# A change to a kernel

A Trainium2 kernel in raw Bass. Each change is traced through the code before it is run; then its result is given, and at the end why.

## The inputs

The reference program's inputs, by name, type and shape:

~~~text
x: float32 [4, 256, 128]
ctx_1024: float32 [4, 256, 128]
mask_BxSxS2_ik0: int32 [4, 256, 256]
L0_xattn_w_q: float32 [128, 128]
L0_xattn_w_k: float32 [128, 128]
L0_xattn_w_v: float32 [128, 128]
L0_xattn_w_o: float32 [128, 128]
L0_xattn_b_o: float32 [128]
L0_ffn_gate_w: float32 [32, 128]
L0_ffn_gate_bias: float32 [32]
L0_ffn_expert_gate: float32 [32, 64, 128]
L0_ffn_expert_up: float32 [32, 64, 128]
L0_ffn_expert_down: float32 [32, 128, 64]
L0_ffn_shared_gate: float32 [128, 128]
L0_ffn_shared_up: float32 [128, 128]
L0_ffn_shared_down: float32 [128, 128]
~~~

## The kernel

This version passes the check below. Parts that the changes do not touch are left out, as marked.

~~~python
from contextlib import ExitStack
import numpy as np
import concourse.bass as bass
from concourse import mybir
F32 = mybir.dt.float32
F32R = mybir.dt.float32r
BF16 = mybir.dt.bfloat16
I32 = mybir.dt.int32
ALU = mybir.AluOpType
ACT = mybir.ActivationFunctionType
AX = mybir.AxisListType
P = 128
B, S, D = 4, 256, 128
H, DK = 16, 8
T = B * S
NC = T // P
QC = S // P
PAIRS = H // 2
PARTS = 3
BLOCKS = 6
STACK = BLOCKS * DK
STACKM = STACK + PARTS
HALFP = P // 2
VW = 32
VSLOT = VW // 2
E, I = 32, 64
NG, GE = 4, 8
TOPK = 8
FF = E * I + 2 * I
NI = FF // P
HALF = T // 2
HC = HALF // P
MASKED = -float(2**30)
QSCALE = float(1.0 / np.sqrt(np.float32(DK)))
EPS = 1e-5
ROUTED_SCALING = 2.5
FILL = -3.0e38
TAKEN = 3.0e38
PART_RING = 4
WB_RING = 3
LAG = 3
PIECES = 4
AHEAD = 12
KSPANS = [(0, S), (S, S), (2 * S, 2 * S)]
QSPANS = [(b * S, S) for b in range(B)]
def build(nc, x, ctxT, wqT, wkT, wvT, woT, bo, maskq, maskT, gwT, gbias, wgT, wuT, wdT,
          ident, identb, ones, qk_dram, m_dram, w_dram, outT):
    with ExitStack() as ctx:
        def sb(name, shape, dt):
            return ctx.enter_context(nc.sbuf_tensor(name, shape, dt))
        def sb_twice(first, then):
            with ExitStack() as early:
                before = [early.enter_context(nc.sbuf_tensor(*t)) for t in first]
            return before, [sb(*t) for t in then]
        def psum(name, shape, dt=F32):
            return ctx.enter_context(nc.psum_tensor(name, shape, dt))
        def sem(name):
            return ctx.enter_context(nc.semaphore(name))
        x_sb = sb("x_sb", [P, NC, D], F32)
        xb_sb = x_sb
        bo_sb = sb("bo_sb", [P, D], F32)
        wo_sb = sb("wo_sb", [P, P], F32)
        id_sb = sb("id_sb", [P, P], F32)
        idb_sb = sb("idb_sb", [P, P], BF16)
        m_sb = sb("m_sb", [P, 2, B, QC, S], I32)
        mq_sb, mt_sb = m_sb[:, 0], m_sb[:, 1]
        biasq = sb("biasq", [P, B, QC, S], BF16)
        biast = sb("biast", [P, B, QC, S], BF16)
        top_bias = sb("top_bias", [P, NC], F32)
        any_key = sb("any_key", [P, NC], F32)
        stats = sb("stats", [P, NC, 6], F32)
        mean_var = sb("mean_var", [P, NC, 2], F32)
        vareps = sb("vareps", [P, NC], F32)
        rstd = sb("rstd", [P, NC], F32)
        rs = sb("rs", [P, NC], F32)
        minus_half = sb("minus_half", [P, NC], F32)
        xn = sb("xn", [P, NC, D], F32)
        xnT = sb("xnT", [P, T], F32)
        stack = sb("stack", [P, PAIRS, 2, T], BF16)
        vs = sb("vs", [P, NC, H, VW], F32)
        def vs_of(u):
            return vs[:, :, :, :].rearrange("p c (g u j) w -> p (c g) u j w", u=2, j=4)[:, :, u]
        sums = sb("sums", [P, 2, QC, S], F32)
        top = sb("top", [P, B, QC, H], F32)
        top_rest = sb("top_rest", [P, QC, H], F32)
        ntop = sb("ntop", [P, QC, PARTS, H], BF16)
        ntopT = sb("ntopT", [PARTS * H, 2, S], BF16)
        (prob,), (gate, gu, hid, hidh, hidl) = sb_twice(
            [("prob", [P, 4, 2, QC, S], F32)],
            [("gate", [P, 3, HALF], F32), ("gu", [P, 2, HALF], F32), ("hid", [P, 3, HALF], F32),
             ("hidh", [P, PART_RING, HALF], F32R), ("hidl", [P, PART_RING, HALF], F32R)])
        (ctxT_sb, qp, kp, rest_q, rest_k, wq_sb, wk_sb, wv_sb), (wdh, wdl, eneg, wfin) = sb_twice(
            [("ctxT_sb", [P, T], F32), ("qp", [P, PARTS, T], BF16), ("kp", [P, PARTS, T], BF16),
             ("rest_q", [P, 2, S], F32), ("rest_k", [P, HALF], F32),
             ("wq_sb", [P, P], F32), ("wk_sb", [P, P], F32), ("wv_sb", [P, P], F32)],
            [("wdh", [P, NI, D], F32R), ("wdl", [P, NI, D], F32R), ("eneg", [P, T], F32),
             ("wfin", [P, HC, E], F32)])
        oT = sb("oT", [P, 2, S], F32)
        zinv = sb("zinv", [P, QC, H // 2], F32)
        o_sb = sb("o_sb", [P, NC, D], F32)
        onT = sb("onT", [P, S], F32)
        stats2 = sb("stats2", [P, NC, 6], F32)
        mean_var2 = sb("mean_var2", [P, NC, 2], F32)
        vareps2 = sb("vareps2", [P, NC], F32)
        rstd2 = sb("rstd2", [P, NC], F32)
        xn2 = xn
        x1 = xnT[:, :].rearrange("p (c d) -> p c d", d=D)
        xh = sb("xh", [P, T], F32R)
        xl = sb("xl", [P, T], F32R)
        gw_sb = sb("gw_sb", [P, E], F32)
        gwh = sb("gwh", [P, E], F32R)
        gwl = sb("gwl", [P, E], F32R)
        gb_sb = sb("gb_sb", [P, E], F32)
        w_sb = sb("w_sb", [P, FF], F32)
        wgh = sb("wgh", [P, FF], F32R)
        wgl = sb("wgl", [P, FF], F32R)
        wuh = sb("wuh", [P, FF], F32R)
        wul = sb("wul", [P, FF], F32R)
# ... lines 119 to 136 left out
        yT = x_sb[:, :, :].rearrange("p c d -> p (c d)")
        s_ps = psum("s_ps", [P, 4, 512])
        t_ps = psum("t_ps", [P, 2, 512])
        o_ps = psum("o_ps", [P, 512])
        m_ps = psum("m_ps", [P, 512])
        m_psb = m_ps[:, :].bitcast(BF16)
        d_xrest, d_ctxrest = sem("loaded_x_rest"), sem("loaded_ctx_rest")
        d_x, d_wq, d_wk, d_wv, d_wo = (sem(f"loaded_{n}") for n in ("x", "wq", "wk", "wv", "wo"))
        d_ctx, d_id, d_idb, d_bo = (sem(f"loaded_{n}") for n in ("ctx", "ident", "identb", "bo"))
        d_mq = [sem(f"loaded_maskq{b}") for b in range(B)]
        d_mt = [sem(f"loaded_maskT{b}") for b in range(B)]
        d_gw, d_gb, d_wg, d_wu, d_wd, d_ones = (sem(f"loaded_{n}") for n in ("gw", "gb", "wg", "wu", "wd", "ones"))
        q_out = [sem(f"q_parts_in_dram{b}") for b in range(B)]
        k_out = [sem(f"k_parts_in_dram{i}") for i in range(len(KSPANS))]
        stack_in = [sem(f"stacks_loaded{b}") for b in range(B)]
        m_out = [sem(f"maxima_in_dram{b}") for b in range(B)]
        m_in = [sem(f"maxima_loaded{b}") for b in range(B)]
        pool_set = sem("pool_set")
        bo_added = sem("bo_added")
        biasq_ready = sem("biasq_ready")
        biast_ready = sem("biast_ready")
        var_ready = sem("var_ready")
        rstd_ready = sem("rstd_ready")
        xn_ready = sem("xn_ready")
        xnT_ps = sem("xnT_ps")
        xnT_ready = sem("xnT_ready")
        k_ps, q_ps = sem("k_ps"), sem("q_ps")
        k_high, q_high = sem("k_high"), sem("q_high")
        k_rest, q_rest = sem("k_rest"), sem("q_rest")
        k_low, q_low = sem("k_low"), sem("q_low")
        v_ps = sem("v_ps")
        v_ready = sem("v_ready")
        dve_step = sem("dve_step")
        s_ready = sem("s_ready")
        top_ready = sem("top_ready")
        ntop_ready = sem("ntop_ready")
        ntopT_ready = sem("ntopT_ready")
        t_ready = sem("t_ready")
        p_ready = sem("p_ready")
        pv_done = sem("pv_done")
        oT_ready = sem("oT_ready")
        m_written = sem("m_written")
        m_read = sem("m_read")
        o_ready = sem("o_ready")
        onT_ready = sem("onT_ready")
        x1_ready = sem("x1_ready")
        var2_ready = sem("var2_ready")
        rstd2_ready = sem("rstd2_ready")
        xn2_ready = sem("xn2_ready")
        xh_ready, xl_ready = sem("xh_ready"), sem("xl_ready")
        w_rounded = sem("w_rounded")
        w_split = sem("w_split")
        gw_split = sem("gw_split")
        eneg_ready = sem("eneg_ready")
        wfin_ready = sem("wfin_ready")
        w_rows_ready = sem("w_rows_ready")
        w_out = [sem(f"routing_in_dram{f}") for f in range(2)]
        wb_in = [sem(f"routing_loaded{n}") for n in range(WB_RING)]
        g_ready, u_ready = sem("g_ready"), sem("u_ready")
        gate_ready = sem("gate_ready")
        gu_ready = sem("gu_ready")
        hid_ready, hidh_ready, hidl_ready = sem("hid_ready"), sem("hidh_ready"), sem("hidl_ready")
        wd_split = sem("wd_split")
        down_done = sem("down_done")
        yT_ready = sem("yT_ready")
        stored = sem("stored")
        uses = [("xnT", 0), ("xnT", 1), ("ntop", 0), ("xnT", 2), ("xnT", 3)]
        for b in range(B):
            if b == B - 1:
                uses += [("eneg", 0)]
            if b >= 1:
                uses += [("o", b - 1, 1), ("on", b - 1), ("proj", b - 1)]
            if b + 1 < B:
                uses += [("ntop", b + 1)]
            uses += [("o", b, 0)]
            if b == B - 1:
                uses += [("wT", 0)]
            if b >= 1:
                uses += [("xn2T", b - 1), ("logit", b - 1)]
        uses += [("o", B - 1, 1), ("on", B - 1), ("proj", B - 1), ("xn2T", B - 1), ("logit", B - 1),
                 ("eneg", 1), ("wT", 1)]
        def use(*key):
            return uses.index(tuple(key))
        pair_col = [(b, p) for b in range(B) for p in range(PAIRS)]
        NP = len(pair_col)
        def chunk_of(k):
            f, i = divmod(k, NI)
            c = (i - f) % NI
            return f, c, (f * (NI - 1) + c if c < NI - 1 else None)
        LAST = NP - AHEAD
        def t_bank(n, j):
            place = (n - LAST) % 3 if n >= LAST else 2
            return t_ps[:, j, :] if place == 2 else s_ps[:, 2 * place + j, :]
        def gu_bank(r, k):
            return s_ps[:, 2 * r + k % 3, :] if k % 3 < 2 else t_ps[:, r, :]
        step_of = {chunk_of(k)[2]: k for k in range(2 * NI)}
        def span_of(b):
            return min(b, len(KSPANS) - 1)
        def k_place(i):
            return t_ps[:, 0, 0:KSPANS[i][1]]
        def q_place(b):
            return t_ps[:, 0 if b == B - 1 else 1, 0:S]
        block = ctx.enter_context(nc.Block())
        @block.sync
        def _(sp):
            xv = x.rearrange("(c p) d -> p c d", p=P)
            sp.dma_start(x_sb[:, 0:QC, :], xv[:, 0:QC, :]).then_inc(d_x, 16)
            sp.dma_start(mq_sb[:, 0, :, :], maskq[0].rearrange("(c p) k -> p c k", p=P)).then_inc(d_mq[0], 16)
            sp.dma_start(wk_sb[:, :], wkT).then_inc(d_wk, 16)
            sp.dma_start(ctxT_sb[:, 0:S], ctxT[:, 0:S]).then_inc(d_ctx, 16)
            sp.dma_start(id_sb[:, :], ident).then_inc(d_id, 16)
            sp.dma_start(wq_sb[:, :], wqT).then_inc(d_wq, 16)
            sp.dma_start(x_sb[:, QC:NC, :], xv[:, QC:NC, :]).then_inc(d_xrest, 16)
            def to_dram(which, parts, span, part, count, block, times, out):
                t0, n = span
                src = parts[:, part:part + count, t0:t0 + n]
                if times > 1:
                    src = src.broadcast_to([P, times, n])
                sp.dma_start(qk_dram[block:block + count * times, :, which, t0:t0 + n].rearrange("c r t -> r c t"),
                             src).then_inc(out, 16)
            def k_to_dram(i):
                sp.wait_ge(k_low, i + 1)
                for block, count in ((0, 3), (3, 2), (5, 1)):
                    to_dram(1, kp, KSPANS[i], 0, count, block, 1, k_out[i])
            def q_to_dram(i):
                sp.wait_ge(q_high, 2 * i + 1)
                to_dram(0, qp, QSPANS[i], 0, 1, 0, 3, q_out[i])
                sp.wait_ge(q_high, 2 * i + 2)
                to_dram(0, qp, QSPANS[i], 1, 1, 3, 2, q_out[i])
                sp.wait_ge(q_low, i + 1)
                to_dram(0, qp, QSPANS[i], 2, 1, 5, 1, q_out[i])
            def stacks_back(b):
                t0, n = QSPANS[b]
                sp.wait_ge(k_out[span_of(b)], 48)
                sp.wait_ge(q_out[b], 48)
                src = qk_dram.rearrange("c (d j p) w t -> j (c d) (p w) t", d=DK, j=2)
                for j in range(2):
                    sp.dma_start(stack[HALFP * j:HALFP * j + STACK, :, :, t0:t0 + n].rearrange("r p w t -> r (p w) t"),
                                 src[j, :, :, t0:t0 + n]).then_inc(stack_in[b], 16)
            sp.dma_start(wv_sb[:, :], wvT).then_inc(d_wv, 16)
            sp.dma_start(idb_sb[:, :], identb).then_inc(d_idb, 16)
            k_to_dram(0)
            sp.dma_start(ctxT_sb[:, S:T], ctxT[:, S:T]).then_inc(d_ctxrest, 16)
            sp.dma_start(mq_sb[:, 1, :, :], maskq[1].rearrange("(c p) k -> p c k", p=P)).then_inc(d_mq[1], 16)
            q_to_dram(0)
            stacks_back(0)
            k_to_dram(1)
            q_to_dram(1)
            stacks_back(1)
            for b in range(B):
                sp.wait_ge(ntopT_ready, b + 1)
                sp.dma_start(m_dram[b], ntopT[:, b % 2, :]).then_inc(m_out[b], 16)
                sp.wait_ge(m_out[b], 16)
                src = m_dram[b].rearrange("(c p j) t -> j c p t", c=PARTS, j=2)
# ... lines 291 to 298 left out
            def store(f):
                sp.wait_ge(yT_ready, f + 1)
                sp.dma_start(outT[:, f * HALF:(f + 1) * HALF], yT[:, f * HALF:(f + 1) * HALF]).then_inc(stored, 16)
# ... lines 302 to 356 left out
            def rstd2_step(b):
                pool.wait_ge(var2_ready, b + 1)
                cs = slice(QC * b, QC * b + QC)
                nc.gpsimd.tensor_tensor(rstd2[:, cs], vareps2[:, cs], minus_half[:, cs], ALU.pow).then_inc(rstd2_ready, 1)
# ... lines 361 to 383 left out
        def _(pe):
            def m_use(*key):
                n = use(*key)
                if n:
                    pe.wait_ge(m_read, n)
            def k_proj(i):
                t0, n = KSPANS[i]
                if i:
                    pe.wait_ge(d_ctxrest, 16)
                    pe.wait_ge(k_rest, i)
                nc.tensor.matmul(k_place(i), wk_sb[:, :], ctxT_sb[:, t0:t0 + n],
                                 start=True, stop=True).then_inc(k_ps, 1)
            def x_transposes(i):
                t0, n = QSPANS[i]
                m_use("xnT", i)
                pe.wait_ge(xn_ready, (t0 + n) // P)
                for c in range(n // P):
                    last = nc.tensor.transpose(m_ps[:, c * P:(c + 1) * P], xn[:, t0 // P + c, :], id_sb[:, :])
                last.then_inc(m_written, 1)
            def q_proj(i):
                t0, n = QSPANS[i]
                pe.wait_ge(xnT_ready, i + 1)
                if i == B - 1:
                    pe.wait_ge(k_rest, len(KSPANS))
                elif i:
                    pe.wait_ge(q_rest, i)
                nc.tensor.matmul(q_place(i), wq_sb[:, :], xnT[:, t0:t0 + n],
                                 start=True, stop=True).then_inc(q_ps, 1)
            def keep_warm(count):
                pe.wait_ge(v_ready, 4)
                for _ in range(count):
                    nc.tensor.matmul(o_ps[:, :], idb_sb[:, :], biasq[:, 0, :, :], start=True, stop=True)
            def v_proj(i):
                pe.wait_ge(v_ready if i else d_wv, 2 * i if i else 16)
                for c in range(4):
                    last = nc.tensor.matmul(o_ps[:, c * P:(c + 1) * P],
                                            ctxT_sb[:, (4 * i + c) * P:(4 * i + c + 1) * P], wv_sb[:, :],
                                            start=True, stop=True)
                last.then_inc(v_ps, 1)
            def scores(n):
# ... lines 424 to 428 left out
                if p == 0:
                    pe.wait_ge(biasq_ready, b + 1)
                    pe.wait_ge(stack_in[b], 32)
                heads = 2 if n < AHEAD else 1
                for j in range(heads):
                    nc.tensor.matmul(s_ps[:, r + j, :], idb_sb[:, :], biasq[:, b, :, :],
# ... lines 435 to 443 left out
            def scores_t(n):
# ... lines 445 to 453 left out
                def mask(j):
                    if n >= LAST + 2:
                        pe.wait_ge(p_ready, 2 * (n - 3) + j + 1)
                    elif n >= LAST:
                        pe.wait_ge(top_ready, n - LAST + NP - 1)
                    elif n >= 1:
                        pe.wait_ge(p_ready, 2 * (n - 1) + j + 1)
                    nc.tensor.matmul(t_bank(n, j), idb_sb[:, :], biast[:, b, :, :],
                                     start=True, stop=False, skip_group_check=True)
                def product(j, c):
                    rows = slice(HALFP * j, HALFP * j + STACKM)
                    return nc.tensor.matmul(t_bank(n, j)[:, c * S:(c + 1) * S],
                                            stack[rows, p, 1, t0 + c * P:t0 + (c + 1) * P],
                                            stack[rows, p, 0, t0:t0 + S],
                                            start=False, stop=True, skip_group_check=True)
                if n + AHEAD < NP:
                    mask(0)
                    mask(1)
# ... lines 472 to 480 left out
            def pv(q):
                b, g, u = q // 4, q // 2 % 2, q % 2
                pe.wait_ge(p_ready, 4 * q + 4)
                if q == 0:
                    pe.wait_ge(v_ready, 4)
                    pe.wait_ge(pool_set, 2)
                if b >= 1 and u == 0:
                    pe.wait_ge(oT_ready, 2 * (b - 1) + g + 1)
                for c in range(QC):
                    for j in range(4):
                        n = 2 * q + j // 2
                        last = nc.tensor.matmul(o_ps[VW * j:VW * (j + 1), g * S:(g + 1) * S],
                                                vs[:, QC * b + c, 8 * g + 4 * u + j, :],
                                                prob[:, n % 4, j % 2, c, :],
                                                start=(u == 0 and c == 0), stop=(u == 1 and c == QC - 1),
                                                skip_group_check=True)
                last.then_inc(pv_done, 1)
            def ntop_transpose(b):
                m_use("ntop", b)
                pe.wait_ge(ntop_ready, b + 1)
                for c in range(QC):
                    last = nc.tensor.transpose(m_psb[0:PARTS * H, c * P:(c + 1) * P], ntop[:, c, :, :], idb_sb[:, :])
                last.then_inc(m_written, 1)
            def o_transpose(b, half):
                m_use("o", b, half)
                pe.wait_ge(oT_ready, 2 * b + half + 1)
                for c in range(QC):
                    last = nc.tensor.transpose(m_ps[:, c * P:(c + 1) * P], oT[:, half, c * P:(c + 1) * P], id_sb[:, :])
                last.then_inc(m_written, 1)
            def on_transpose(b):
                m_use("on", b)
                pe.wait_ge(o_ready, 2 * b + 2)
                for c in range(QC):
                    last = nc.tensor.transpose(m_ps[:, c * P:(c + 1) * P], o_sb[:, QC * b + c, :], id_sb[:, :])
                last.then_inc(m_written, 1)
            def out_proj(b):
                m_use("proj", b)
                pe.wait_ge(onT_ready, b + 1)
                if b == 0:
                    pe.wait_ge(d_wo, 16)
                for c in range(QC):
                    last = nc.tensor.matmul(m_ps[:, c * P:(c + 1) * P], onT[:, c * P:(c + 1) * P], wo_sb[:, :],
                                            start=True, stop=True)
                last.then_inc(m_written, 1)
            def xn2_transpose(b):
                m_use("xn2T", b)
                pe.wait_ge(xn2_ready, b + 1)
                for c in range(QC):
                    last = nc.tensor.transpose(m_ps[:, c * P:(c + 1) * P], xn2[:, QC * b + c, :], id_sb[:, :])
                last.then_inc(m_written, 1)
            def logits(b):
                m_use("logit", b)
                pe.wait_ge(xl_ready, b + 1)
                if b == 0:
                    pe.wait_ge(gw_split, 2)
                t = slice(b * S, (b + 1) * S)
                out = m_ps[0:E, 0:S]
                nc.tensor.matmul(out, gwh[:, :], xh[:, t], start=True, stop=False)
                nc.tensor.matmul(out, gwh[:, :], xl[:, t], start=False, stop=False)
                nc.tensor.matmul(out, gwl[:, :], xh[:, t], start=False, stop=True).then_inc(m_written, 1)
            def eneg_transpose(f):
                m_use("eneg", f)
                pe.wait_ge(eneg_ready, 2 * f + 2)
                for c in range(HC):
                    last = nc.tensor.transpose(m_ps[:, c * E:(c + 1) * E],
                                               eneg[0:E, (HC * f + c) * P:(HC * f + c + 1) * P], id_sb[0:E, 0:E])
                last.then_inc(m_written, 1)
            def w_transpose(f):
                m_use("wT", f)
                pe.wait_ge(wfin_ready, f + 1)
                for c in range(HC):
                    last = nc.tensor.transpose(m_ps[0:E, c * P:(c + 1) * P], wfin[:, c, :], id_sb[:, :])
                last.then_inc(m_written, 1)
            def y_bank(f):
                return o_ps if f == 0 else m_ps
            def residual(f):
                if f == 0:
                    pe.wait_ge(oT_ready, 2 * B)
                else:
                    m_use("wT", 1)
                    pe.wait_ge(m_read, use("wT", 1) + 1)
                pe.wait_ge(x1_ready, 2 * f + 2)
                for c in range(HC):
                    nc.tensor.matmul(y_bank(f)[:, c * P:(c + 1) * P], x1[:, HC * f + c, :], id_sb[:, :],
                                     start=(c == 0), stop=False, skip_group_check=True)
            def gate_up(k):
                f, c, _ = chunk_of(k)
                t = slice(f * HALF, (f + 1) * HALF)
                w = slice(c * P, (c + 1) * P)
                if k % NI == 0:
                    pe.wait_ge(xl_ready, 2 * f + 2)
                if k == 0:
                    pe.wait_ge(w_split, 2)
                if k < 3:
                    pe.wait_ge(p_ready, (2 * (NP - 2) + 1, 2 * (NP - 1), 2 * NP)[k])
                for r, (hi, lo, ready, free) in enumerate(((wgh, wgl, g_ready, gate_ready),
                                                           (wuh, wul, u_ready, gu_ready))):
                    if k >= 3:
                        pe.wait_ge(free, k - 2)
                    out = gu_bank(r, k)
                    nc.tensor.matmul(out, hi[:, w], xh[:, t], start=True, stop=False)
                    nc.tensor.matmul(out, hi[:, w], xl[:, t], start=False, stop=False)
                    nc.tensor.matmul(out, lo[:, w], xh[:, t], start=False, stop=True).then_inc(ready, 1)
            def down(k):
                f, c, _ = chunk_of(k)
                pe.wait_ge(hidh_ready, k + 1)
                if k == 0:
                    pe.wait_ge(wd_split, PIECES + 1)
                out, h, l = y_bank(f)[:, :], hidh[:, k % PART_RING, :], hidl[:, k % PART_RING, :]
                nc.tensor.matmul(out, wdh[:, c, :], h, start=False, stop=False, skip_group_check=True)
                nc.tensor.matmul(out, wdl[:, c, :], h, start=False, stop=False, skip_group_check=True)
                pe.wait_ge(hidl_ready, k + 1)
                nc.tensor.matmul(out, wdh[:, c, :], l, start=False, stop=(k % NI == NI - 1),
                                 skip_group_check=True).then_inc(down_done, 1)
            pe.wait_ge(d_wk, 16)
            pe.wait_ge(d_ctx, 16)
            k_proj(0)
            pe.wait_ge(d_id, 16)
            x_transposes(0)
            pe.wait_ge(d_wq, 16)
            q_proj(0)
            k_proj(1)
            v_proj(0)
            x_transposes(1)
            k_proj(2)
            q_proj(1)
            pe.wait_ge(d_idb, 16)
            for n in range(AHEAD):
                scores(n)
                if n == PAIRS + 1:
                    ntop_transpose(0)
                    v_proj(1)
                    x_transposes(2)
                    q_proj(2)
                if n == PAIRS + 2:
                    keep_warm(12)
                    x_transposes(3)
                    keep_warm(4)
                    q_proj(3)
            for n in range(NP):
                b, p = pair_col[n]
                if n >= 1 and n + AHEAD < NP:
                    scores(n + AHEAD)
                scores_t(n)
                if n == 0:
                    scores(AHEAD)
                if n >= 2 and n % 2 == 0:
                    pv(n // 2 - 1)
                if (b, p) == (B - 1, 0):
                    eneg_transpose(0)
                if b >= 1 and p == 1:
                    o_transpose(b - 1, 1)
                if b >= 1 and p == 2:
                    on_transpose(b - 1)
                if b >= 1 and p == 3:
                    out_proj(b - 1)
                if p == 4 and b + 1 < B:
                    ntop_transpose(b + 1)
                if p == 5:
                    o_transpose(b, 0)
                if (b, p) == (B - 1, 6):
                    w_transpose(0)
                if b >= 1 and p == 6:
                    xn2_transpose(b - 1)
                if b >= 1 and p == 7:
                    logits(b - 1)
            gate_up(0)
            pv(NP // 2 - 1)
            gate_up(1)
            residual(0)
            o_transpose(B - 1, 1)
            steps = {2: lambda: on_transpose(B - 1), 3: lambda: out_proj(B - 1),
                     6: lambda: xn2_transpose(B - 1), 7: lambda: logits(B - 1), 8: lambda: eneg_transpose(1),
                     NI - 1: lambda: w_transpose(1), NI: lambda: residual(1)}
            for k in range(2, 2 * NI + LAG):
                if k < 2 * NI:
                    gate_up(k)
                if k >= LAG:
                    down(k - LAG)
                if k in steps:
                    steps[k]()
        @block.scalar
        def _(act):
            def high_part(i, ps, place, span, parts, high, scale):
                t0, n = span
                act.wait_ge(ps, i + 1)
                nc.scalar.activation(parts[:, 0, t0:t0 + n], place, ACT.Copy, scale=scale).then_inc(high, 1)
            def mid_part(i, span, parts, high, rest_ready, rest):
                t0, n = span
                act.wait_ge(rest_ready, i + 1)
                nc.scalar.activation(parts[:, 1, t0:t0 + n], rest[:, 0:n], ACT.Copy).then_inc(high, 1)
            def v_copy(i):
                act.wait_ge(v_ps, i + 1)
                for u in range(2):
                    src = o_ps[:, :].rearrange("p (c u j d) -> p c u j d", u=2, j=4, d=DK)[:, :, u]
                    nc.scalar.activation(vs_of(u)[:, 8 * i:8 * i + 8, :, u * VSLOT:u * VSLOT + DK], src,
                                         ACT.Copy).then_inc(v_ready, 1)
            def xnT_copy(i):
                t0, n = QSPANS[i]
                act.wait_ge(m_written, use("xnT", i) + 1)
                nc.scalar.activation(xnT[:, t0:t0 + n], m_ps[:, 0:n], ACT.Copy).then_inc(m_read, 1)
                act.wait_ge(m_read, use("xnT", i) + 1)
                act.sem_inc(xnT_ready, 1)
            def ntopT_copy(b):
                act.wait_ge(m_written, use("ntop", b) + 1)
                if b >= 2:
                    act.wait_ge(m_out[b - 2], 16)
                nc.scalar.activation(ntopT[:, b % 2, :], m_psb[0:PARTS * H, 0:S], ACT.Copy).then_inc(m_read, 1)
                act.wait_ge(m_read, use("ntop", b) + 1)
                act.sem_inc(ntopT_ready, 1)
            def exp(n):
                if n >= 4:
                    act.wait_ge(pv_done, (n - 4) // 2 + 1)
                for j in range(2):
                    act.wait_ge(t_ready, 2 * n + j + 1)
                    nc.scalar.activation(prob[:, n % 4, j, :, :].rearrange("p c q -> p (c q)"), t_bank(n, j),
                                         ACT.Exp).then_inc(p_ready, 1)
            def oT_copy(h):
                act.wait_ge(pv_done, 2 * h + 2)
                if h >= 2:
                    act.wait_ge(m_written, use("o", h // 2 - 1, h % 2) + 1)
                nc.scalar.activation(oT[:, h % 2, :], o_ps[:, h % 2 * S:(h % 2 + 1) * S], ACT.Copy).then_inc(oT_ready, 1)
            def onT_copy(b):
                act.wait_ge(m_written, use("on", b) + 1)
                nc.scalar.activation(onT[:, :], m_ps[:, 0:S], ACT.Copy).then_inc(m_read, 1)
                act.wait_ge(m_read, use("on", b) + 1)
                act.sem_inc(onT_ready, 1)
            def xh_copy(b):
                act.wait_ge(m_written, use("xn2T", b) + 1)
                nc.scalar.activation(xh[:, b * S:(b + 1) * S], m_ps[:, 0:S], ACT.Copy).then_inc(xh_ready, 1)
            def eneg_step(b):
                act.wait_ge(m_written, use("logit", b) + 1)
                nc.scalar.activation(eneg[0:E, b * S:(b + 1) * S], m_ps[0:E, 0:S], ACT.Exp, scale=-1.0).then_inc(m_read, 1)
                act.wait_ge(m_read, use("logit", b) + 1)
                act.sem_inc(eneg_ready, 1)
            def w_rows_copy(f):
                act.wait_ge(m_written, use("wT", f) + 1)
                nc.scalar.activation(w_rows[0:E, f * HALF:(f + 1) * HALF], m_ps[0:E, 0:HALF], ACT.Copy).then_inc(m_read, 1)
                act.wait_ge(m_read, use("wT", f) + 1)
                act.sem_inc(w_rows_ready, 1)
            def w_high(r, i):
                if i == 0:
                    act.wait_ge((d_wg, d_wu)[r], 16)
                c = slice(i * FF // PIECES, (i + 1) * FF // PIECES)
                nc.scalar.activation((wgh, wuh)[r][:, c], w_sb[:, c], ACT.Copy).then_inc(w_rounded, 1)
            def silu(k):
                act.wait_ge(g_ready, k + 1)
                if k >= 3:
                    act.wait_ge(gu_ready, k - 2)
                nc.scalar.activation(gate[:, k % 3, :], gu_bank(0, k), ACT.Silu).then_inc(gate_ready, 1)
            def hidden_high(k):
                act.wait_ge(hid_ready, k + 1)
                if k >= PART_RING:
                    act.wait_ge(down_done, k - PART_RING + 1)
                nc.scalar.activation(hidh[:, k % PART_RING, :], hid[:, k % 3, :], ACT.Copy).then_inc(hidh_ready, 1)
            def wd_high(i):
                if i == 0:
                    for out in q_out + k_out:
                        act.wait_ge(out, 48)
                    act.wait_ge(v_ps, 2)
                    act.wait_ge(d_wd, 16)
                c = slice(i * FF // PIECES, (i + 1) * FF // PIECES)
                nc.scalar.activation(wdh[:, :, :].rearrange("p c d -> p (c d)")[:, c],
                                     wd_sb[:, :, :].rearrange("p c d -> p (c d)")[:, c], ACT.Copy).then_inc(wd_split, 1)
            def y_copy(f):
                act.wait_ge(down_done, (f + 1) * NI)
                bank = o_ps if f == 0 else m_ps
                nc.scalar.activation(yT[:, f * HALF:(f + 1) * HALF], bank[:, :], ACT.Copy).then_inc(yT_ready, 1)
            def k_high_part(i):
                high_part(i, k_ps, k_place(i), KSPANS[i], kp, k_high, 1.0)
            def k_mid_part(i):
                mid_part(i, KSPANS[i], kp, k_high, k_rest, rest_k)
            def q_high_part(i):
                high_part(i, q_ps, q_place(i), QSPANS[i], qp, q_high, QSCALE)
            def q_mid_part(i):
                mid_part(i, QSPANS[i], qp, q_high, q_rest, rest_q[:, i % 2, :])
            for i in range(2):
                k_high_part(i)
                k_mid_part(i)
                xnT_copy(i)
                q_high_part(i)
                q_mid_part(i)
            v_copy(0)
            k_high_part(2)
            act.wait_ge(stack_in[0], 32)
            for b in range(2, B):
                act.dma_start(mq_sb[:, b, :, :], maskq[b].rearrange("(c p) k -> p c k", p=P)).then_inc(d_mq[b], 16)
            for b in range(B):
                act.dma_start(mt_sb[:, b, :, :], maskT[b].rearrange("(c p) k -> p c k", p=P)).then_inc(d_mt[b], 16)
            for j in range(2):
                act.dma_start(stack[HALFP * j + STACK:HALFP * j + STACKM, :, 1, :],
                              ones.rearrange("c (p t) -> c p t", p=PAIRS)).then_inc(d_ones, 16)
            ntopT_copy(0)
            v_copy(1)
            xnT_copy(2)
            k_mid_part(2)
            q_high_part(2)
            q_mid_part(2)
            xnT_copy(3)
            q_high_part(3)
            q_mid_part(3)
            for n in range(NP):
                b, p = pair_col[n]
                exp(n)
                if n >= 4 and n % 4 == 0:
                    oT_copy(n // 4 - 1)
                if 2 <= n < 2 + PIECES:
                    w_high(0, n - 2)
                if 12 <= n < 12 + PIECES:
                    w_high(1, n - 12)
                if 16 <= n < 16 + PIECES:
                    wd_high(n - 16)
                if b >= 1 and p == 2:
                    onT_copy(b - 1)
                if p == 4 and b + 1 < B:
                    ntopT_copy(b + 1)
                if (b, p) == (B - 1, 6):
                    w_rows_copy(0)
                if b >= 1 and p == 6:
                    xh_copy(b - 1)
                if b >= 1 and p == 7:
                    eneg_step(b - 1)
            silu(0)
            oT_copy(NP // 4 - 1)
            steps = {2: lambda: onT_copy(B - 1), 6: lambda: xh_copy(B - 1), 7: lambda: eneg_step(B - 1),
                     NI - 1: lambda: w_rows_copy(1)}
            steps[NI + LAG] = lambda: y_copy(0)
            for k in range(1, 2 * NI + 1):
                if k < 2 * NI:
                    silu(k)
                hidden_high(k - 1)
                if k in steps:
                    steps[k]()
            y_copy(1)
        @block.vector
        def _(dve):
            chain = [0]
            def link(ins):
                chain[0] += 1
                ins.then_inc(dve_step, 1)
                dve.wait_ge(dve_step, chain[0])
            def bias_q(b):
                dve.wait_ge(d_mq[b], 16)
                link(nc.vector.tensor_scalar(biasq[:, b, :, :], mq_sb[:, b, :, :], 0.0, MASKED,
                                             ALU.is_equal, ALU.mult))
                dve.sem_inc(biasq_ready, 1)
            def keys_left(b):
                if b >= 2:
                    dve.wait_ge(biasq_ready, b + 1)
                cs = slice(QC * b, QC * b + QC)
                link(nc.vector.tensor_reduce(top_bias[:, cs], biasq[:, b, :, :], AX.X, ALU.max))
                link(nc.vector.tensor_scalar(any_key[:, cs], top_bias[:, cs], MASKED, None, ALU.is_gt))
            def moments(a, e, src, st, mv, ve, ready):
                for c in range(a, e):
                    last = nc.vector.bn_stats(st[:, c, :], src[:, c, :])
                link(last)
                for c in range(a, e):
                    last = nc.vector.bn_aggr(mv[:, c, :], st[:, c, :])
                link(last)
                nc.vector.tensor_scalar(ve[:, a:e], mv[:, a:e, 1], EPS, None, ALU.add).then_inc(ready, 1)
            def normalise(i):
                a, e = QSPANS[i][0] // P, sum(QSPANS[i]) // P
                dve.wait_ge(rstd_ready, min(i, 1) + 1)
                link(nc.vector.tensor_tensor(rs[:, a:e], rstd[:, a:e], any_key[:, a:e], ALU.mult))
                for c in range(a, e):
                    nc.vector.tensor_scalar(xn[:, c, :], x_sb[:, c, :], mean_var[:, c, 0:1], rs[:, c:c + 1],
                                            ALU.subtract, ALU.mult).then_inc(xn_ready, 1)
            def rest_step(i, place, span, parts, high, rest_ready, rest, scale):
                t0, n = span
                dve.wait_ge(high, 2 * i + 1)
                nc.vector.scalar_tensor_tensor(out=rest[:, 0:n], in0=place, scalar=scale,
                                               in1=parts[:, 0, t0:t0 + n], op0=ALU.mult,
                                               op1=ALU.subtract).then_inc(rest_ready, 1)
            def low_step(i, span, parts, high, rest_ready, rest, low):
                t0, n = span
                dve.wait_ge(high, 2 * i + 2)
                dve.wait_ge(rest_ready, i + 1)
                nc.vector.tensor_tensor(parts[:, 2, t0:t0 + n], rest[:, 0:n], parts[:, 1, t0:t0 + n],
                                        ALU.subtract).then_inc(low, 1)
            def row_max(n):
                b, p = pair_col[n]
                r = 2 * (n % 2)
                dve.wait_ge(s_ready, n + 1)
                if n >= AHEAD:
                    dve.wait_ge(top_ready, n - 1)
                    for c in range(QC):
                        nc.vector.tensor_tensor_reduce(
                            sums[:, n % 2, c, :], s_ps[:, r + 1, c * S:(c + 1) * S], biasq[:, b, c, :], 1.0, -3.0e38,
                            ALU.add, ALU.max, top[:, b, c, 2 * p + 1:2 * p + 2])
                    nc.vector.tensor_reduce(top[:, b, :, 2 * p],
                                            s_ps[:, r, :].rearrange("q (c k) -> q c k", c=QC),
                                            AX.X, ALU.max).then_inc(top_ready, 1)
                    return
                nc.vector.tensor_reduce(top[:, b, :, 2 * p:2 * p + 2].rearrange("q c j -> q j c"),
                                        s_ps[:, r:r + 2, :].rearrange("q j (c k) -> q j c k", c=QC),
                                        AX.X, ALU.max).then_inc(top_ready, 1)
            def minus_top(b):
                dve.wait_ge(top_ready, PAIRS * (b + 1))
                if b >= 1:
                    dve.wait_ge(m_written, use("ntop", b - 1) + 1)
                link(nc.vector.tensor_scalar(ntop[:, :, 0, :], top[:, b, :, :], -1.0, None, ALU.mult))
                link(nc.vector.scalar_tensor_tensor(out=top_rest[:, :, :], in0=top[:, b, :, :], scalar=-1.0,
                                                    in1=ntop[:, :, 0, :], op0=ALU.mult, op1=ALU.subtract))
                link(nc.vector.tensor_copy(ntop[:, :, 1, :], top_rest[:, :, :]))
                nc.vector.tensor_tensor(ntop[:, :, 2, :], top_rest[:, :, :], ntop[:, :, 1, :],
                                        ALU.subtract).then_inc(ntop_ready, 1)
            def divide(b, half):
                n = use("o", b, half)
                dve.wait_ge(m_written, n + 1)
                src = m_ps[:, 0:S].rearrange("q (c h w) -> q c h w", c=QC, w=VSLOT)
                link(nc.vector.reciprocal(zinv[:, :, :], src[:, :, :, DK]))
                dst = o_sb[:, QC * b:QC * b + QC, half * D // 2:(half + 1) * D // 2]
                link(nc.vector.tensor_tensor(dst.rearrange("q c (h d) -> q c h d", d=DK), src[:, :, :, 0:DK],
                                             zinv[:, :, :].unsqueeze(3).broadcast_to([P, QC, H // 2, DK]), ALU.mult))
                dve.sem_inc(m_read, 1)
                dve.sem_inc(o_ready, 1)
            def x1_add(b):
                dve.wait_ge(m_written, use("proj", b) + 1)
                if b == 0:
                    dve.wait_ge(bo_added, 1)
                cs = slice(QC * b, QC * b + QC)
                link(nc.vector.tensor_tensor(x1[:, cs, :], m_ps[:, 0:S].rearrange("p (c d) -> p c d", c=QC),
                                             xb_sb[:, cs, :], ALU.add))
                dve.sem_inc(m_read, 1)
                dve.sem_inc(x1_ready, 1)
            def x1_moments(b):
                moments(QC * b, QC * b + QC, x1, stats2, mean_var2, vareps2, var2_ready)
            def normalise2(b):
                dve.wait_ge(rstd2_ready, b + 1)
                for c in range(QC * b, QC * b + QC):
                    last = nc.vector.tensor_scalar(xn2[:, c, :], x1[:, c, :], mean_var2[:, c, 0:1],
                                                   rstd2[:, c:c + 1], ALU.subtract, ALU.mult)
                last.then_inc(xn2_ready, 1)
            def xl_step(b):
                dve.wait_ge(xh_ready, b + 1)
                t = slice(b * S, (b + 1) * S)
                link(nc.vector.tensor_tensor(xl[:, t], m_ps[:, 0:S], xh[:, t].bitcast(F32), ALU.subtract))
                dve.sem_inc(m_read, 1)
                dve.sem_inc(xl_ready, 1)
# ... lines 920 to 922 left out
                def scores_step():
                    dve.wait_ge(m_written, use("eneg", f) + 1)
                    if f == 0:
                        dve.wait_ge(d_gb, 16)
                        dve.wait_ge(pool_set, 2)
                    link(nc.vector.tensor_scalar(wfin[:, cs, :], m_ps[:, 0:HC * E].rearrange("p (c e) -> p c e", c=HC),
                                                 1.0, None, ALU.add))
                    dve.sem_inc(m_read, 1)
                    link(nc.vector.reciprocal(score[:, cs, :], wfin[:, cs, :]))
                    link(nc.vector.tensor_tensor(choice[:, cs, :], score[:, cs, :],
                                                 gb_sb[:, :].unsqueeze(1).broadcast_to([P, HC, E]), ALU.add))
                def best_of_groups():
                    for c in chunks:
                        for g in range(NG):
                            last = nc.vector.max(gtop[:, c, g, :], choice[:, c, g * GE:(g + 1) * GE])
                    link(last)
                def group_scores():
                    link(nc.vector.tensor_tensor(gscore[:, cs, 0:NG], gtop[:, cs, :, 0], gtop[:, cs, :, 1], ALU.add))
                    for c in chunks:
                        last = nc.vector.max(gbest[:, c, :], gscore[:, c, :])
                    link(last)
                    link(nc.vector.tensor_copy(gtake[:, cs, 0:2], gbest[:, cs, 0:2]))
                def chosen_groups():
                    for c in chunks:
                        last = nc.vector.match_replace(gleft[:, c, :], gtake[:, c, :], gscore[:, c, :], TAKEN)
                    link(last)
                    link(nc.vector.tensor_scalar(gmask[:, cs, :], gleft[:, cs, 0:NG], TAKEN, None, ALU.is_equal))
                    link(nc.vector.tensor_tensor(cmask[:, cs, :].rearrange("p c (g e) -> p c g e", e=GE),
                                                 choice[:, cs, :].rearrange("p c (g e) -> p c g e", e=GE),
                                                 gmask[:, cs, :].unsqueeze(3).broadcast_to([P, HC, NG, GE]), ALU.mult))
                def chosen_experts():
                    for c in chunks:
                        last = nc.vector.max(ebest[:, c, :], cmask[:, c, :])
                    link(last)
                    for c in chunks:
                        last = nc.vector.match_replace(eleft[:, c, :], ebest[:, c, :], cmask[:, c, :], TAKEN)
                    link(last)
                def chosen_scores():
                    link(nc.vector.scalar_tensor_tensor(out=wsel[:, cs, :], in0=eleft[:, cs, :], scalar=TAKEN,
                                                        in1=score[:, cs, :], op0=ALU.is_equal, op1=ALU.mult))
                    link(nc.vector.tensor_reduce(wsum[:, cs], wsel[:, cs, :], AX.X, ALU.add))
                def weights():
                    link(nc.vector.tensor_scalar(wsum[:, cs], wsum[:, cs], 1e-20, None, ALU.add))
                    link(nc.vector.reciprocal(winv[:, cs], wsum[:, cs]))
                    nc.vector.scalar_tensor_tensor(out=wfin[:, cs, :], in0=wsel[:, cs, :], scalar=ROUTED_SCALING,
                                                   in1=winv[:, cs].unsqueeze(2).broadcast_to([P, HC, E]),
                                                   op0=ALU.mult, op1=ALU.mult).then_inc(wfin_ready, 1)
                return [scores_step, best_of_groups, group_scores, chosen_groups, chosen_experts, chosen_scores,
                        weights]
            def hidden(k):
                _, _, n = chunk_of(k)
                if k == 0:
                    dve.wait_ge(pv_done, NP // 2)
                dve.wait_ge(gate_ready, k + 1)
                dve.wait_ge(u_ready, k + 1)
                if k >= 3:
                    dve.wait_ge(hidl_ready, k - 2)
                routed = n is not None
                dst = gu[:, k % 2, :] if routed else hid[:, k % 3, :]
                nc.vector.tensor_tensor(dst, gu_bank(1, k), gate[:, k % 3, :], ALU.mult).then_inc(gu_ready, 1)
                dve.wait_ge(gu_ready, k + 1)
                if not routed:
                    dve.sem_inc(hid_ready, 1)
                    return
                dve.wait_ge(wb_in[n % WB_RING], 16 * (n // WB_RING + 1))
                nc.vector.tensor_tensor(hid[:, k % 3, :], wb_sb[:, n % WB_RING, :], gu[:, k % 2, :], ALU.mult).then_inc(hid_ready, 1)
            def k_rest_step(i):
                rest_step(i, k_place(i), KSPANS[i], kp, k_high, k_rest, rest_k, 1.0)
            def k_low_step(i):
                low_step(i, KSPANS[i], kp, k_high, k_rest, rest_k, k_low)
            def q_rest_step(i):
                rest_step(i, q_place(i), QSPANS[i], qp, q_high, q_rest, rest_q[:, i % 2, :], QSCALE)
            def q_low_step(i):
                low_step(i, QSPANS[i], qp, q_high, q_rest, rest_q[:, i % 2, :], q_low)
            dve.wait_ge(d_x, 16)
            moments(0, QC, x_sb, stats, mean_var, vareps, var_ready)
            bias_q(0)
            keys_left(0)
            normalise(0)
            k_rest_step(0)
            k_low_step(0)
            dve.wait_ge(d_xrest, 16)
            moments(QC, NC, x_sb, stats, mean_var, vareps, var_ready)
            q_rest_step(0)
            q_low_step(0)
            bias_q(1)
            keys_left(1)
            normalise(1)
            k_rest_step(1)
            k_low_step(1)
            q_rest_step(1)
            q_low_step(1)
            for n in range(PAIRS):
                row_max(n)
            minus_top(0)
            keys_left(2)
            normalise(2)
            k_rest_step(2)
            row_max(PAIRS)
            q_rest_step(2)
            k_low_step(2)
            q_low_step(2)
            keys_left(3)
            normalise(3)
            row_max(PAIRS + 1)
            q_rest_step(3)
            row_max(PAIRS + 2)
            q_low_step(3)
            row_max(PAIRS + 3)
            first_routing = {0: (0, 1), 1: (2, 3), 2: (4,), 4: (5, 6)}
            for n in range(NP):
                b, p = pair_col[n]
                if n + AHEAD < NP:
                    row_max(n + AHEAD)
                    if (n + AHEAD) % PAIRS == PAIRS - 1:
                        minus_top((n + AHEAD) // PAIRS)
                if b >= 1 and p == 1:
                    divide(b - 1, 1)
                if b >= 1 and p == 3:
                    x1_add(b - 1)
                    x1_moments(b - 1)
                if b >= 1 and p == 5:
                    normalise2(b - 1)
                if p == 5:
                    divide(b, 0)
                if b >= 1 and p == 6:
                    xl_step(b - 1)
                if b == B - 1:
                    for i in first_routing.get(p, ()):
                        routing(0)[i]()
            steps = {2: lambda: divide(B - 1, 1), 4: lambda: x1_add(B - 1), 5: lambda: x1_moments(B - 1),
                     6: lambda: normalise2(B - 1), 7: lambda: xl_step(B - 1)}
            steps.update({NI - 8 + n: step for n, step in enumerate(routing(1))})
            for k in range(2 * NI):
                if k in steps:
                    steps[k]()
                hidden(k)
_OUT = "outT"
def kernel(**inputs):
    import ml_dtypes
    import concourse.bacc as bacc
    from concourse.bass_utils import run_bass_kernel_spmd
    a = {k: np.asarray(v) for k, v in inputs.items()}
    bf = ml_dtypes.bfloat16
    def in_turn(w):
        return w.reshape(2, 4, 2, DK, D).transpose(0, 2, 1, 3, 4).reshape(D, D)
    def by_feature(w):
        return in_turn(w).reshape(PAIRS, 2, DK, D).transpose(3, 2, 1, 0).reshape(D, D)
    arrays = {
        "x": a["x"].reshape(T, D),
        "ctxT": a["ctx_1024"].reshape(T, D).T,
        "wqT": by_feature(a["L0_xattn_w_q"]),
        "wkT": by_feature(a["L0_xattn_w_k"]),
        "wvT": in_turn(a["L0_xattn_w_v"]).T,
        "woT": a["L0_xattn_w_o"].T,
        "bo": a["L0_xattn_b_o"],
        "maskq": a["mask_BxSxS2_ik0"],
        "maskT": a["mask_BxSxS2_ik0"].transpose(0, 2, 1),
        "gwT": a["L0_ffn_gate_w"].T,
        "gbias": a["L0_ffn_gate_bias"],
        "wgT": np.concatenate([a["L0_ffn_expert_gate"].reshape(E * I, D), a["L0_ffn_shared_gate"]]).T,
        "wuT": np.concatenate([a["L0_ffn_expert_up"].reshape(E * I, D), a["L0_ffn_shared_up"]]).T,
        "wdT": np.concatenate([a["L0_ffn_expert_down"].transpose(0, 2, 1).reshape(E * I, D),
                               a["L0_ffn_shared_down"].T]),
        "ident": np.eye(P, dtype=np.float32),
        "identb": np.eye(P).astype(bf),
        "ones": np.ones((PARTS, PAIRS * T), bf),
    }
    arrays = {f"in_{k}": np.ascontiguousarray(v) for k, v in arrays.items()}
    nc = bacc.Bacc("TRN2", target_bir_lowering=False, num_devices=1)
    args = [nc.dram_tensor(k, v.shape, mybir.dt.from_np(v.dtype), kind="ExternalInput").ap()
            for k, v in arrays.items()]
    scratch = [nc.dram_tensor("qk_blocks", [BLOCKS, P, 2, T], BF16, kind="Internal").ap(),
               nc.dram_tensor("maxima", [B, PARTS * H, S], BF16, kind="Internal").ap(),
               nc.dram_tensor("routing", [2, E, HALF], F32, kind="Internal").ap()]
    out = nc.dram_tensor(_OUT, [D, T], F32, kind="ExternalOutput").ap()
    build(nc, *args, *scratch, out)
    r = run_bass_kernel_spmd(nc, [arrays], core_ids=[0])
    return r.results[0][_OUT].T.reshape(B, S, D)
~~~

## The check

Each version is built for the chip and then run in the instruction-level simulator with its race detector on. The run must end, and the outputs must be finite and agree with the reference within bounds. A version can fail by a data race, a semaphore race, a deadlock, NaN or inf, wrong values, a read of memory that it has not written, or a refusal by the build. The simulator fills memory that was never written with NaN and refuses most reads of bytes that still belong to an earlier tile.

## Change 1, to the kernel above

~~~diff
--- before.py
+++ after.py
@@ -40,7 +40,7 @@
 WB_RING = 3
 LAG = 3
 PIECES = 4
-AHEAD = 12
+AHEAD = 13
 KSPANS = [(0, S), (S, S), (2 * S, 2 * S)]
 QSPANS = [(b * S, S) for b in range(B)]
 def build(nc, x, ctxT, wqT, wkT, wvT, woT, bo, maskq, maskT, gwT, gbias, wgT, wuT, wdT,
@@ -209,10 +209,10 @@
             if b + 1 < B:
                 uses += [("ntop", b + 1)]
             uses += [("o", b, 0)]
+            if b >= 1:
+                uses += [("xn2T", b - 1), ("logit", b - 1)]
             if b == B - 1:
                 uses += [("wT", 0)]
-            if b >= 1:
-                uses += [("xn2T", b - 1), ("logit", b - 1)]
         uses += [("o", B - 1, 1), ("on", B - 1), ("proj", B - 1), ("xn2T", B - 1), ("logit", B - 1),
                  ("eneg", 1), ("wT", 1)]
         def use(*key):
@@ -638,12 +638,12 @@
                     ntop_transpose(b + 1)
                 if p == 5:
                     o_transpose(b, 0)
-                if (b, p) == (B - 1, 6):
-                    w_transpose(0)
                 if b >= 1 and p == 6:
                     xn2_transpose(b - 1)
                 if b >= 1 and p == 7:
                     logits(b - 1)
+                if (b, p) == (B - 1, 7):
+                    w_transpose(0)
             gate_up(0)
             pv(NP // 2 - 1)
             gate_up(1)
@@ -794,12 +794,12 @@
                     onT_copy(b - 1)
                 if p == 4 and b + 1 < B:
                     ntopT_copy(b + 1)
-                if (b, p) == (B - 1, 6):
-                    w_rows_copy(0)
                 if b >= 1 and p == 6:
                     xh_copy(b - 1)
                 if b >= 1 and p == 7:
                     eneg_step(b - 1)
+                if (b, p) == (B - 1, 7):
+                    w_rows_copy(0)
             silu(0)
             oT_copy(NP // 4 - 1)
             steps = {2: lambda: onT_copy(B - 1), 6: lambda: xh_copy(B - 1), 7: lambda: eneg_step(B - 1),
@@ -1028,8 +1028,9 @@
             q_rest_step(3)
             row_max(PAIRS + 2)
             q_low_step(3)
-            row_max(PAIRS + 3)
-            first_routing = {0: (0, 1), 1: (2, 3), 2: (4,), 4: (5, 6)}
+            for n in range(PAIRS + 3, AHEAD):
+                row_max(n)
+            first_routing = {0: (0,), 1: (1,), 2: (2, 3), 3: (4,), 4: (5,), 6: (6,)}
             for n in range(NP):
                 b, p = pair_col[n]
                 if n + AHEAD < NP:
~~~

### Trace

1. Hunks in order.
   - `AHEAD = 13`: changes `LAST` from 20 to 19, `heads`, `t_bank`, and the `s_ps`/`t_ps` rotation.
   - `uses`: `("wT", 0)` moves behind `("xn2T", 2)` and `("logit", 2)`, on `m_ps`, `m_written`, `m_read`.
   - PE: `w_transpose(0)` goes from p=6 to p=7, after `logits(2)`.
   - ACT: `w_rows_copy(0)` goes to p=7, after `eneg_step(2)`.
   - DVE: the prologue runs `row_max(11)` and `row_max(12)`, and `first_routing` is spread out.

2. Score pipeline. The PE prologue issues scores 0..12. The loop issues 13 after `scores_t(0)`, 14 at n=1, and 31 at n=18. DVE runs row_max 0..12, then 13 at n=0 and 31 at n=18. Each index occurs once on both sides. `heads = 2 if n < AHEAD` and `if n >= AHEAD` in `row_max` switch together at 13. `row_max(13)` waits `top_ready` 12, so row_max(12) has completed. The middle of `scores` is partly left out, but it is unchanged.

3. Can the earlier scores(16) and scores(24) starve? They are issued at n=3 and n=11 and need `biasq_ready` 3 and 4. `keys_left(2)` and `keys_left(3)` in the DVE prologue already wait for those values, so they are met early. `stack_in[2]` and `stack_in[3]` are fed by partly omitted sync lines. Formerly scores(16) preceded `ntop_transpose(1)` in iteration 4, and scores(24) preceded `ntop_transpose(2)` in iteration 12. Neither load can depend on those transposes in a version that ended. The new positions still follow `ntop_transpose(0)` and `ntop_transpose(1)` respectively.

4. `minus_top` 1, 2, 3 now runs at DVE n=2, 10, 18. Its `m_written` wait names ntop 0, 1, 2, produced in the PE prologue and at n=4, 12. Those come earlier. The consuming transposes at n=4, 12, 20 keep their `ntop_ready` waits.

5. PSUM rotation.
   - n=18 uses `t_ps`.
   - n=19 takes s banks 0,1 after `top_ready` 19-19+31=31, which is row_max(30), the last reader of those banks.
   - n=20 takes banks 2,3 after `top_ready` 32, which is row_max(31).
   - n=21 returns to `t_ps` and waits `p_ready` 37/38, exp(18).
   - n=22 waits exp(19) for banks 0,1.
   - n=31 has place 12%3=0, banks 0,1, and waits `p_ready` 57/58, exp(28), same place. The loop itself closes.

6. Does the tail agree? exp(29) reads banks 2,3, exp(30) reads `t_ps`, exp(31) reads banks 0,1. `gate_up(0)` writes banks 0 and 2 but waits only `p_ready` 61, the first half of exp(30). Bank 0 is read by exp(31), j=0, which makes `p_ready` 63. By that wait alone there is a race. `pv(15)`, which waits 64, comes after `gate_up(0)`, so it does not help.

7. Step 6 must be weighed with the moved transpose. Before `gate_up(0)`, PE runs `logits(2)` and then `w_transpose(0)`. The latter calls `m_use("wT", 0)`, demanding the read of `("logit", 2)`. That increment belongs to the ACTIVATE in `eneg_step(2)`, issued on ACT after both halves of exp(31). The Trainium skill (PSUM page) calls the ScalarE queue strict FIFO and says engine-attached updates fire on completion. ACT therefore finishes exp(31) before `eneg_step(2)` finishes. Could another `m_read` increment fill the count? Every use waits for all earlier reads, and the next increment, by `w_rows_copy(0)`, needs `w_transpose(0)` written. It cannot. Bank 0 is closed, and so is bank 1 for `gate_up(1)`. Bank 2 was read by exp(29), covered by 61; `t_ps` at k=2 waits 64.

8. The `uses` order at b=3 is eneg 0, o(2,1), on 2, proj 2, o(3,0), xn2T 2, logit 2, wT 0, then o(3,1). PE issues at p=0,1,2,3,5,6,7,7, then `o_transpose(3,1)` after the loop. These match. ACT does `eneg_step(2)` then `w_rows_copy(0)`, the same order.

9. Is there a cycle? `w_transpose(0)` needs `wfin_ready` 1 from DVE p=6, after `xl_step(2)`. That needs `xh_copy(2)` at ACT n=30 and `xn2_transpose(2)` at PE n=30, all earlier than p=7. `w_rows_copy(0)` waits for PE before `silu(0)`, and PE does not need silu(0) there. `hidden(0)` waits for the routing load, but PE and ACT can issue the transpose and copy first.

10. Routing steps run 0; 1; 2,3; 4; 5; 6: all seven, once, in order. Each of steps 0..5 ends with `link`, so values are visible across the new gaps. Part of `routing` and its allocations is left out; printed writes of the interleaved `divide`, `x1_add`, `normalise2` name other buffers. `wfin` is rewritten for f=1 only after `m_written` for `("eneg", 1)`, later on PE than `w_transpose(0)`.

11. The `prob` overlay: `silu(0)` writes `gate` over slot 0 (pair 28), read by `pv(14)`. `g_ready` comes from `gate_up(0)`, later on PE, whose matmuls complete in order. `hidden(0)` still waits `pv_done` 16.

12. No fault survives. The riskiest access is `gate_up(0)` into bank 0 against exp(31); it is closed by `m_use("wT", 0)` through `eneg_step(2)`. The remaining risk is the unseen lines and that indirect ordering. The forecast is a pass.

Verdict before the run: it passes the check (chance of passing: 84 in 100).

### Result

The version passed the check.

## Why change 1 passed

A near version failed with a data race:

~~~text
PsumBankConflict: PSUM bank conflict (core 0): PE WRITE(s_ps) and the earlier Activation READ(s_ps) both use PSUM bank 0, partitions 0-31, and nothing orders them: the earlier instruction is Activation instruction #125 and engine PE is only synchronized with Activation instructions through #124.
Prior Instruction I-1942 : ACT Activation wait:S[t_ready]>=63 out=[dt.float32@prob_set+3072:[[4096, 128], [1, 512]]] in=[dt.float32@s_ps_set:[[2048, 128], [1, 512]], 0, 1, 0] func=ActivationFunctionType.Exp  update:S[p_ready]++1
[cut]
~~~

From that version to this one:

~~~diff
--- before.py
+++ after.py
@@ -210,8 +210,8 @@
                 uses += [("ntop", b + 1)]
             uses += [("o", b, 0)]
+            if b >= 1:
+                uses += [("xn2T", b - 1), ("logit", b - 1)]
             if b == B - 1:
                 uses += [("wT", 0)]
-            if b >= 1:
-                uses += [("xn2T", b - 1), ("logit", b - 1)]
         uses += [("o", B - 1, 1), ("on", B - 1), ("proj", B - 1), ("xn2T", B - 1), ("logit", B - 1),
                  ("eneg", 1), ("wT", 1)]
@@ -639,10 +639,10 @@
                 if p == 5:
                     o_transpose(b, 0)
-                if (b, p) == (B - 1, 6):
-                    w_transpose(0)
                 if b >= 1 and p == 6:
                     xn2_transpose(b - 1)
                 if b >= 1 and p == 7:
                     logits(b - 1)
+                if (b, p) == (B - 1, 7):
+                    w_transpose(0)
             gate_up(0)
             pv(NP // 2 - 1)
@@ -795,10 +795,10 @@
                 if p == 4 and b + 1 < B:
                     ntopT_copy(b + 1)
-                if (b, p) == (B - 1, 6):
-                    w_rows_copy(0)
                 if b >= 1 and p == 6:
                     xh_copy(b - 1)
                 if b >= 1 and p == 7:
                     eneg_step(b - 1)
+                if (b, p) == (B - 1, 7):
+                    w_rows_copy(0)
             silu(0)
             oT_copy(NP // 4 - 1)
@@ -1031,5 +1031,5 @@
             for n in range(PAIRS + 3, AHEAD):
                 row_max(n)
-            first_routing = {0: (0, 1), 1: (2, 3), 2: (4,), 4: (5, 6)}
+            first_routing = {0: (0,), 1: (1,), 2: (2, 3), 3: (4,), 4: (5,), 6: (6,)}
             for n in range(NP):
                 b, p = pair_col[n]
~~~

With `AHEAD = 13`, `LAST` is 19, so `t_bank(31, 0)` has place (31-19)%3 = 0: `s_ps` bank 0. With `AHEAD = 12`, pair 31 had place 2, `t_ps`, and that protected `gate_up(0)`, whose wait reaches only `p_ready` 61, the first half of `exp(30)`. `gate_up(0)` writes bank 0 first, while `exp(31)` half 0 raises `p_ready` to 63.

The order now comes through `m_ps`. `w_transpose(0)` runs before `gate_up(0)`, and `m_use("wT", 0)` waits for the `m_read` of `eneg_step(2)`. ACT issues that ACTIVATE after both halves of `exp(31)`, and the Trainium skill's PSUM page gives ScalarE strict FIFO with engine-attached increments at completion.

The near version did `w_transpose(0)` at p == 6. Its last wait before `gate_up(0)`, in `logits(2)`, reached back through `xl_step(2)` only to `xh_copy(2)`, ahead of `exp(31)`. The message names the pair's ACT side: `wait:S[t_ready]>=63` is 2*31+0+1, and `prob_set+3072` is slot 3, half 0. PE was "only synchronized with Activation instructions through #124", likely `xh_copy(2)`; #125 is the Exp. The PE write is likely the first matmul of `gate_up(0)`. Deciding rule, from the message: accesses to one PSUM bank and the same 32-partition quadrant by two engines must be ordered.

On a chip. No chip run of this version is shown, and a pass in the simulator leaves that open.

The trace in hindsight. The forecast was right. Steps 6 and 7 decided it: they found that `p_ready` 61 leaves bank 0 open against `exp(31)`, then closed it through `m_use("wT", 0)` and `eneg_step(2)`. The near run confirms the first half, that bank 0 is open without the moved transpose; the pass of this version bears out the second.

Step 2 is false in "`row_max(13)` waits `top_ready` 12, so row_max(12) has completed": a count of 12 means `row_max(0)` to `row_max(11)` are complete. Pair 11 is also the last earlier one in the same `s_ps` banks, so the slip changes nothing.

Steps 2, 3 and 10 rest partly on left-out lines of `scores`, the sync queue and `routing`. The pass settles these doubts in the simulator, including the stack loads for `scores(16)` and `scores(24)` and the absence of a cycle in step 9.

To carry over. When a lookahead constant shifts a PSUM bank rotation, recompute which bank the last trips use and compare it with the hard-coded waits of the next phase's first writes. If such a wait falls short, look for an ordering chain through another semaphore whose engine-attached increment follows the last reader on its own queue.
